# A change to a kernel

A Trainium2 kernel in raw Bass. Each change is traced through the code before it is run; then its result is given, and at the end why.

## The inputs

From the reference program:

~~~python
kernel_name = 'mk_adaln_d1_jaxref_r8_6ee873'
~~~

The reference program's inputs, by name, type and shape:

~~~text
L0_attn_x: float32 [2, 2048, 128]
L0_attn_enc_q: float32 [8, 128, 16]
L0_attn_enc_v: float32 [8, 128, 16]
L0_attn_metric_w1: float32 [128, 64]
L0_attn_metric_b1: float32 [64]
L0_attn_metric_w2: float32 [64, 128]
L0_attn_metric_b2: float32 [128]
L0_attn_base_metric: float32 [8, 16]
L0_attn_hebb_U: float32 [8, 16, 4]
L0_attn_hebb_V: float32 [8, 4, 16]
L0_attn_decoder: float32 [128, 128]
L0_ffn_w_freq_real: float32 [128, 128]
L0_ffn_w_freq_imag: float32 [128, 128]
L0_ffn_bias: float32 [128]
L0_c: float32 [2, 128]
L0_wmod: float32 [128, 768]
~~~

## The kernel

This version passes the check below. Parts that the changes do not touch are left out, as marked.

~~~python
import concourse.bass as bass
from concourse import mybir
from contextlib import ExitStack
F32 = mybir.dt.float32
BF16 = mybir.dt.bfloat16
ALU = mybir.AluOpType
ACT = mybir.ActivationFunctionType
AX = mybir.AxisListType.X
B, T, D = 2, 2048, 128
NH, HD, RANK = 8, 16, 4
WINDOW, TOPK = 64, 32
MLP = 64
P = 128
BLK = P // NH
SPAN = BLK - 1 + WINDOW
GB = 4
GQ = GB * BLK
PAIRS = B * T // P
PB = T // P
PAD = WINDOW
TP = T + PAD
UNIT = 512
UNITS = T // UNIT
UT = UNIT // P
ROUNDS = TOPK // 8
OUTSIDE = -2.0 ** 60
LEFT_OUT = 1024.0
TAKEN = -2.0 ** 100
PQ = P // 4
# ... lines 30 to 45 left out
def build(nc, x, weights, consts, out):
    ctx = ExitStack()
    with ctx:
        def sb(name, shape, dt=F32):
            return ctx.enter_context(nc.sbuf_tensor(name, shape, dt))
        def sem(name):
            return ctx.enter_context(nc.semaphore(name))
        X = sb("X", [P, PAIRS, D])
        CO = sb("CO", [P, CONST_W])
        WE = sb("WE", [P, WEIGHT_W])
        def co(name):
            a, w = CONST_COLS[name]
            return CO[:, a:a + w]
        def we(name):
            a, w = WEIGHT_COLS[name]
            return WE[:, a:a + w]
        ident = co("ident")
        HT = sb("HT", [P, B * TP])
        Q = sb("Q", [P, B * TP])
        Q2 = sb("Q2", [P, B * TP])
# ... lines 66 to 75 left out
        gates = sb("gates", [P, 2, B, D])
        gate_abs = sb("gate_abs", [P, 2, B, D])
        gate_sign = sb("gate_sign", [P, 2, B, D])
        DEC = sb("DEC", [P, B, D])
        R1T = sb("R1T", [P, D])
        R2T = sb("R2T", [P, D])
        FF = sb("FF", [P, B, D])
        FB = sb("FB", [P, B, D])
        UB = sb("UB", [NH * RANK, NH, HD])
        HEB = sb("HEB", [P, NH, HD])
# ... lines 86 to 88 left out
        met = sb("met", [P, 6, B])
        bb = sb("bb", [P, 2])
        eps = sb("eps", [P, 4])
        HM2 = sb("HM2", [P, B, NH])
        QM2 = sb("QM2", [P, B * TP])
        HV = sb("HV", [P, 2, P])
        A = sb("A", [P, 2, GB, NH, BLK])
        S = sb("S", [P, 2, GB, SPAN])
        R = sb("R", [P, 2, GB, SPAN])
        first8 = sb("first8", [P, 2, GB, 8])
        Y = sb("Y", [P, 2, GB, SPAN])
        U = sb("U", [P, 2, GB, SPAN])
        top8 = sb("top8", [P, GB, 8])
        W = sb("W", [P, 2, GB, P])
        WT = sb("WT", [P, 2, GB, NH, BLK])
        V = sb("V", [P, 2, 2, P])
        DEN = sb("DEN", [P, P])
# ... lines 106 to 117 left out
        O = sb("O", [P, P])
        X1 = sb("X1", [P, D])
        stats2 = sb("stats2", [P, 6])
# ... lines 121 to 126 stand in the diff
        bank = [ctx.enter_context(nc.psum_tensor(f"bank{k}", [P, 512], F32)) for k in range(8)]
        pS = [bank[k][:, 0:GB * SPAN].rearrange("p (k j) -> p k j", k=GB) for k in range(2)]
        pW = [bank[2 + k][:, :].rearrange("p (k c) -> p k c", k=GB) for k in range(2)]
        pV = bank[4][:, 0:P]
        pC = bank[5][:, 0:P]
        pD = bank[6][:, 3 * P:4 * P]
# ... lines 133 to 139 stand in the diff
        consts_loaded = [sem(f"consts_loaded{k}") for k in range(2)]
        cleared = sem("cleared")
        act_step = sem("act_step")
# ... lines 143 to 147 left out
        gate_product = sem("gate_product")
# ... lines 149 to 153 left out
        h_ready = sem("h_ready")
        qmm_ready = sem("qmm_ready")
        q_ready = sem("q_ready")
        q2_ready = sem("q2_ready")
        padded = sem("padded")
# ... lines 159 to 163 left out
        metric_ready = sem("metric_ready")
        key_norms_ready = sem("key_norms_ready")
        consts_b_ready = sem("consts_b_ready")
        gate_abs_ready = sem("gate_abs_ready")
        spectrum_product = sem("spectrum_product")
        spectrum_ready = sem("spectrum_ready")
        ff_product = sem("ff_product")
        ub_ready = sem("ub_ready")
        heb_product = sem("heb_product")
        setup_done = sem("setup_done")
        expanded = sem("expanded")
        scores_ready = sem("scores_ready")
        scores_copied = sem("scores_copied")
        first8_ready = sem("first8_ready")
        dist2_ready = sem("dist2_ready")
        chain = sem("chain")
        distance_ready = sem("distance_ready")
        group_taken = sem("group_taken")
        left_out_ready = sem("left_out_ready")
        exponent_ready = sem("exponent_ready")
# ... lines 184 to 194 left out
        den_ready = sem("den_ready")
        lnden_ready = sem("lnden_ready")
        rden_ready = sem("rden_ready")
        cn_ready = sem("cn_ready")
# ... lines 199 to 202 left out
        gate_ready = sem("gate_ready")
# ... lines 204 to 206 left out
        att_ready = sem("att_ready")
        x1_copied = sem("x1_copied")
# ... lines 209 to 214 stand in the diff
        y_ready = sem("y_ready")
        out_ready = sem("out_ready")
        stored = sem("stored")
        LAG = 2
        def need(eng, s, value):
            if not isinstance(value, int) or value > 0:
                eng.wait_ge(s, value)
        def known(k, count):
            return not isinstance(k, int) or 0 <= k < count
        def column(i, u=0):
            return i * P + (i // PB) * PAD + u * GQ
        def run(eng, body):
            for i in range(LAG):
                body(i)
            with eng.Fori(LAG, PAIRS - 1) as i:
# ... lines 230 to 235 stand in the diff
        block = ctx.enter_context(nc.Block())
        @block.sync
        def _(sp):
            for w in range(B * UNITS):
                rows = x[w // UNITS, (w % UNITS) * UNIT:(w % UNITS + 1) * UNIT, :]
                sp.dma_start(X[:, w * UT:(w + 1) * UT, :],
                             rows.rearrange("(k p) d -> p k d", p=P)).then_inc(x_loaded[w], 16)
            def store(i):
                k = i - 2
                if known(k, PAIRS):
# ... lines 246 to 250 left out
        def _(pool):
            g = nc.gpsimd
# ... lines 253 to 270 stand in the diff
                    need(pool, scores_ready, n - 1)
                    q = Q[:, bass.ds(column(i, u), GQ)].rearrange("p (k h t) -> p k h t", k=GB, h=1)
                    m = HM2[:, (i // PB), :].rearrange("p (k h t) -> p k h t", k=1, t=1)
                    g.tensor_tensor(A[:, u], q.to_broadcast([P, GB, NH, BLK]),
                                    m.to_broadcast([P, GB, NH, BLK]), ALU.mult).then_inc(expanded, 1)
            def frame(i, u):
                n = 2 * i + u
                if known(n, 2 * PAIRS):
                    need(pool, v_ready, n - 1)
                    g.tensor_copy(HV[:, u], HT[:, bass.ds(column(i, u), P)]).then_inc(frame_copied, 1)
            def distance(n, u):
                if known(n, 2 * PAIRS):
                    need(pool, first8_ready, n + 1)
                    g.tensor_tensor(Y[:, u], first8[:, u, :, 0:1].to_broadcast([P, GB, SPAN]),
                                    S[:, u], ALU.subtract).then_inc(dist2_ready, 1)
            def exponent(n, u):
                if known(n, 2 * PAIRS):
                    need(pool, left_out_ready, n + 1)
# ... lines 289 to 295 stand in the diff
                                    ALU.subtract).then_inc(newton_step, 1)
# ... lines 297 to 302 stand in the diff
                    need(pool, newton_step, 4 * k + 3)
                    need(pool, heb_ready, k + 1)
                    g.tensor_tensor(CG[:], CR[:], G[:], ALU.add).then_inc(newton_step, 1)
                    need(pool, newton_step, 4 * k + 4)
                    need(pool, att_ready, k)
                    g.tensor_tensor(O[:], CG[:], Q[:, bass.ds(column(k), P)], ALU.mult).then_inc(o_ready, 1)
            def hebbian(k):
                if known(k, PAIRS):
                    need(pool, gate_ready, k + 1)
                    need(pool, qh_copied, k + 1)
                    need(pool, o_ready, k)
                    g.tensor_tensor(G[:], G0[:], QH[:], ALU.mult).then_inc(heb_ready, 1)
            def body(i):
# ... lines 316 to 321 stand in the diff
                exponent(2 * i, 0)
                scaled(i - 1)
                distance(2 * i + 1, 1)
# ... lines 325 to 330 stand in the diff
        @block.scalar
        def _(act):
# ... lines 333 to 335 left out
            act.dma_start(CO[:, 0:early_c], consts[:, 0:early_c]).then_inc(consts_loaded[0], 16)
            act.dma_start(CO[:, early_c:], consts[:, early_c:]).then_inc(consts_loaded[1], 16)
            act.dma_start(WE[:, early_w:], weights[:, early_w:]).then_inc(weights_loaded[1], 16)
            steps = [0]
            def then(ins):
                steps[0] += 1
                ins.then_inc(act_step, 1)
                act.wait_ge(act_step, steps[0])
# ... lines 344 to 346 left out
            a.activation(silu_c[:, 0], we("c_t"), ACT.Exp, scale=-1.0).then_inc(silu_exp_ready, 1)
            def rstd_unit(w):
                tiles = slice(w * UT, (w + 1) * UT)
                act.wait_ge(stats1_ready, w + 1)
                then(a.activation(lnv1[:, tiles], mv1[:, tiles, 1], ACT.Ln, bias=eps[:, 0:1]))
                a.activation(rstd1[:, tiles], lnv1[:, tiles], ACT.Exp, scale=-0.5).then_inc(rstd1_ready, 1)
            def modulated(w):
                b = w // UNITS
                act.wait_ge(xt1_ready, w + 1)
                a.activation(HT[:, unit_cols(w)], bank[w % 2][:, :], ACT.Identity,
                             bias=mod[:, 0, b:b + 1], scale=mod[:, 1, b:b + 1]).then_inc(h_ready, 1)
            def queries(w):
# ... lines 359 to 364 stand in the diff
                             bias=we("b1")[0:MLP, :]).then_inc(hidden_ready, 1)
                a.preload_act_table_set(TABLE)
            def softplus(b):
                act.wait_ge(metric_product, b + 1)
                then(a.activation(met[:, 0, b:b + 1], bank[2][:, 18:19], ACT.Identity, bias=bb[:, 1:2], scale=0.1))
                then(a.activation(met[:, 1, b:b + 1], met[:, 0, b:b + 1], ACT.Abs))
                then(a.activation(met[:, 2, b:b + 1], met[:, 1, b:b + 1], ACT.Exp, scale=-1.0))
                a.activation(met[:, 3, b:b + 1], met[:, 2, b:b + 1], ACT.Ln, bias=1.0).then_inc(softplus_ready, 1)
# ... lines 373 to 375 left out
            act.wait_ge(mod_ready, 1)
            modulated(0)
# ... lines 378 to 397 stand in the diff
                    a.activation(Y[:, u], Y[:, u], ACT.Relu).then_inc(chain, 1)
            def ln_distance(n, u):
                if known(n, 2 * PAIRS):
                    need(act, chain, 2 * n + 1)
                    a.activation(Y[:, u], Y[:, u], ACT.Ln, bias=eps[:, 1:2]).then_inc(chain, 1)
            def distance(n, u):
                if known(n, 2 * PAIRS):
                    need(act, chain, 2 * n + 2)
                    a.activation(Y[:, u], Y[:, u], ACT.Exp, scale=0.5).then_inc(distance_ready, 1)
            def left_out(n, u):
                if known(n, 2 * PAIRS):
                    need(act, group_taken, n + 1)
                    a.activation(U[:, u], R[:, u], ACT.Relu, bias=eps[:, 3:4],
                                 scale=LEFT_OUT / -OUTSIDE).then_inc(left_out_ready, 1)
            def weigh(n, u):
                if known(n, 2 * PAIRS):
# ... lines 414 to 418 left out
                    a.activation(frame, Y[:, u], ACT.Exp, scale=-1.0).then_inc(weights_ready, 1)
            def values(n, u):
                if known(n, 2 * PAIRS):
                    need(act, v_ready, n + 1)
                    need(act, context_ready, n - 1)
                    dst = V[:, u].rearrange("p s (a s2 d) -> p a s s2 d", s2=2, d=HD)
                    for s in range(2):
                        ins = a.activation(dst[:, :, s, s, :],
                                           pV.rearrange("p (a s d) -> p a s d", s=2, d=HD)[:, :, s, :], ACT.Relu)
                    ins.then_inc(v_copied, 1)
            def weights_t(n, u):
                if known(n, 2 * PAIRS):
                    need(act, wt_ready, n + 1)
                    need(act, context_ready, n - 1)
                    a.activation(WT[:, u], pW[u], ACT.Copy).then_inc(wt_copied, 1)
            def denominator(k):
# ... lines 435 to 443 stand in the diff
                    a.activation(LQ[:], pN, ACT.Ln, bias=eps[:, 2:3]).then_inc(lnq_ready, 1)
                    a.activation(QH[:], pH, ACT.Copy, scale=0.1).then_inc(qh_copied, 1)
                    need(act, lnq_ready, k + 1)
                    a.activation(IQ[:], LQ[:], ACT.Exp, scale=-0.5).then_inc(invq_ready, 1)
            def rstd(k):
# ... lines 449 to 456 stand in the diff
                    b = k // PB
                    a.activation(H2[:], pT, ACT.Identity, bias=mod[:, 3, bass.ds(b, 1)],
                                 scale=mod[:, 4, bass.ds(b, 1)]).then_inc(h2_ready, 1)
            def result(k):
                if known(k, PAIRS):
                    need(act, y_ready, k + 1)
                    need(act, stored, 16 * k)
                    a.activation(OUT[:], pY, ACT.Copy).then_inc(out_ready, 1)
            def residual(k):
                if known(k, PAIRS):
                    need(act, att_ready, k + 1)
                    need(act, y_ready, k)
                    a.activation(X1[:], pA, ACT.Copy).then_inc(x1_copied, 1)
            def body(i):
# ... lines 471 to 499 stand in the diff
            v = nc.vector
            steps = [0]
            def then(ins):
                steps[0] += 1
                ins.then_inc(dve_step, 1)
                dve.wait_ge(dve_step, steps[0])
            for c, e in enumerate((1e-5, 1e-8, 1e-18, LEFT_OUT)):
                last = v.memset(eps[:, c:c + 1], e)
            last.then_inc(eps_ready, 1)
            def moments1(w):
                dve.wait_ge(x_loaded[w], 16)
                for k in range(w * UT, (w + 1) * UT):
                    last = v.bn_stats(stats1[:, k], X[:, k])
                then(last)
                for k in range(w * UT, (w + 1) * UT):
                    last = v.bn_aggr(mv1[:, k], stats1[:, k])
                last.then_inc(stats1_ready, 1)
            def normed1(w):
                dve.wait_ge(rstd1_ready, w + 1)
                need(dve, xt1_ready, w - 1)
                for k in range(w * UT, (w + 1) * UT):
                    ins = v.tensor_scalar(XN1[:, w % 2, (k % UT) * P:(k % UT + 1) * P], X[:, k],
                                          mv1[:, k, 0:1], rstd1[:, k:k + 1], ALU.subtract, ALU.mult)
                ins.then_inc(xn1_ready, 1)
            def signal(b):
                dve.wait_ge(q_ready, (b + 1) * UNITS)
                v.tensor_reduce(sig[:, 0, b:b + 1], qsum[:, b:b + 1], AX, ALU.add)
                then(v.tensor_reduce(sig[:, 1, b:b + 1],
                                     Q[:, b * TP:b * TP + T].rearrange("p (n e) -> p n e", e=8)[:, :, 7], AX, ALU.add))
                then(v.tensor_scalar(sig[:, 0, b:b + 1], sig[:, 0, b:b + 1], 1.0 / T, None, ALU.mult))
                v.scalar_tensor_tensor(sig[:, 2, b:b + 1], sig[:, 1, b:b + 1], 0.5 / (T // 8), sig[:, 0, b:b + 1],
                                       ALU.mult, ALU.add).then_inc(signal_ready, 1)
            def metric(b):
                dve.wait_ge(softplus_ready, b + 1)
                then(v.scalar_tensor_tensor(met[:, 4, b:b + 1], met[:, 0, b:b + 1], 0.0, met[:, 3, b:b + 1],
# ... lines 535 to 543 stand in the diff
            then(v.tensor_tensor(silu_c[:, 3], silu_c[:, 2], we("c_t"), ALU.mult))
            for b in range(B):
                last = v.tensor_copy(silu_rows[:, b], silu_c[:, 3, b:b + 1].to_broadcast([P, P]))
            last.then_inc(silu_ready, 1)
            moments1(0)
            dve.wait_ge(mod_product, 1)
            pm = bank[2][:, 0:6 * B].rearrange("p (j b) -> p j b", b=B)
            for j, add in ((0, 0.0), (1, 1.0), (3, 0.0), (4, 1.0)):
                last = v.tensor_scalar(mod[:, j], pm[:, j], add, None, ALU.add)
            last.then_inc(mod_ready, 1)
# ... lines 554 to 559 stand in the diff
                    dve.wait_ge(consts_loaded[1], 16)
                    dve.wait_ge(weights_loaded[1], 16)
                    v.tensor_copy(ident_b[:], ident)
# ... lines 563 to 601 stand in the diff
                for k in range(GB):
# ... lines 603 to 608 stand in the diff
                if r == 0:
                    dve.sem_inc(first8_ready)
            def end_group(n, u):
                if known(n, 2 * PAIRS):
                    dve.wait_ge(marked, (u + 1) * GB * ROUNDS)
                    if u:
                        dve.sem_clear(marked)
                        dve.sem_clear(top8_found)
                    dve.sem_inc(group_taken)
            def normalise(k):
                if known(k, PAIRS):
                    need(dve, rden_ready, k + 1)
                    need(dve, context_ready, 2 * k + 2)
                    v.tensor_tensor(CN[:], pC, RD[:], ALU.mult).then_inc(cn_ready, 1)
            def gate(k):
                if known(k, PAIRS):
                    need(dve, invq_ready, k + 1)
                    need(dve, heb_ready, k)
                    v.scalar_tensor_tensor(G0[:], pN, 0.04, IQ[:], ALU.is_gt, ALU.mult).then_inc(gate_ready, 1)
            def moments(k):
                if known(k, PAIRS):
                    need(dve, x1_copied, k + 1)
                    v.bn_stats(stats2[:], X1[:]).then_inc(stats2_found, 1)
            def moments_out(k):
                if known(k, PAIRS):
# ... lines 634 to 671 stand in the diff
            t = nc.tensor
            pe.wait_ge(weights_loaded[0], 16)
            pe.wait_ge(silu_ready, 1)
            for j in range(6):
                last = t.matmul(bank[2][:, j * B:(j + 1) * B], we("wmod")[:, j * D:(j + 1) * D], silu_c[:, 3],
                                start=True, stop=True)
            last.then_inc(mod_product, 1)
            def gate_rows():
                for n, j in enumerate((2, 5)):
                    for b in range(B):
                        at = (n * B + b) * D
                        last = t.matmul(bank[3][:, at:at + D], silu_rows[:, b], we("wmod")[:, j * D:(j + 1) * D],
                                        start=True, stop=True)
                last.then_inc(gate_product, 1)
            def spectrum():
                pe.wait_ge(consts_loaded[1], 16)
                pe.wait_ge(weights_loaded[1], 16)
                for n, (w0, m0, w1, m1) in enumerate((("w_re", "cos", "w_im", "sin"), ("w_im", "cos", "w_re", "msin"))):
                    o = bank[4][:, n * D:(n + 1) * D]
                    t.matmul(o, we(w0), co(m0), start=True, stop=False)
                    last = t.matmul(o, we(w1), co(m1), start=False, stop=True)
                last.then_inc(spectrum_product, 1)
            def turned(w):
                pe.wait_ge(xn1_ready, w + 1)
                need(pe, h_ready, w - 1)
                for c in range(UT):
                    last = t.transpose(bank[w % 2][:, c * P:(c + 1) * P], XN1[:, w % 2, c * P:(c + 1) * P], ident)
                last.then_inc(xt1_ready, 1)
            def hidden(b):
                pe.wait_ge(signal_ready, b + 1)
                t.matmul(bank[2][0:MLP, 16:17], we("w1"), sig[:, 2, b:b + 1], start=True,
                         stop=True).then_inc(hidden_product, 1)
            def metric(b):
                pe.wait_ge(hidden_ready, b + 1)
                t.matmul(bank[2][:, 18:19], we("w2")[0:MLP, :], mlp[:, b:b + 1], start=True,
                         stop=True).then_inc(metric_product, 1)
# ... lines 708 to 737 stand in the diff
                    need(pe, expanded, n + 1)
                    need(pe, scores_copied, n - 1)
                    own = QM2[:, bass.ds(column(i, u), P)]
                    spans = bass.AP(tensor=own.tensor, offset=own.offset,
                                    ap=[list(own.ap[0]), [BLK, GB], [1, SPAN]])
                    t.matmul(pS[u], co("minus_head"), spans, start=True, stop=False)
                    t.matmul(pS[u], ident_b[:], window_b[:].rearrange("p (k j) -> p k j", k=1).to_broadcast([P, GB, SPAN]),
                             start=False, stop=False)
                    for k in range(GB):
                        keys = bass.ds(column(i, u) + k * BLK, SPAN)
# ... lines 748 to 753 stand in the diff
                    need(pe, v_copied, n)
                    if u == 0:
                        need(pe, out_ready, i - 1)
                    need(pe, frame_copied, n + 1)
                    t.matmul(pV, HV[:, u], we("enc_v"), start=True,
                             stop=True).then_inc(v_ready, 1)
            def weights_t(n, u):
                if known(n, 2 * PAIRS):
                    need(pe, weights_ready, n + 1)
                    need(pe, wt_copied, n - 1)
                    for k in range(GB):
                        last = t.transpose(pW[u][:, k], W[:, u, k], ident)
                    last.then_inc(wt_ready, 1)
            def context(i, u):
# ... lines 768 to 777 stand in the diff
                            last = t.matmul(pD[a * PQ:(a + 1) * PQ, u * GQ:(u + 1) * GQ], ones[:, s, :],
                                            WT[:, u, :, 2 * a + s, :], start=(s == 0), stop=(s == 1))
                    last.then_inc(den_summed, 1)
                    need(pe, v_copied, n + 1)
                    need(pe, cn_ready, i)
                    for a in range(4):
                        for s in range(2):
                            last = t.matmul(pC[a * PQ:(a + 1) * PQ, u * GQ:(u + 1) * GQ], V[:, u, s, a * PQ:(a + 1) * PQ],
                                            WT[:, u, :, 2 * a + s, :], start=(s == 0), stop=(s == 1))
# ... lines 787 to 794 stand in the diff
                    t.matmul(pH, HEB[:].rearrange("p h d -> p (h d)"), Q[:, cols], start=True,
                             stop=True).then_inc(norms_ready, 1)
# ... lines 797 to 802 stand in the diff
                             stop=True).then_inc(att_ready, 1)
# ... lines 804 to 810 stand in the diff
                    b = bass.ds(k // PB, 1)
                    need(pe, x1_copied, k + 1)
                    need(pe, v_copied, min(2 * k + 4, 2 * PAIRS) if isinstance(k, int) else 2 * k + 4)
                    t.matmul(pY, ident, X1[:], start=True, stop=False)
                    t.matmul(pY, co("row0"), FB[:, b].rearrange("p o d -> p (o d)"), start=False, stop=False)
                    need(pe, h2_ready, k + 1)
                    t.matmul(pY, H2[:], FF[:, b].rearrange("p o d -> p (o d)"), start=False,
# ... lines 818 to 829 stand in the diff
                values(i, 0)
                scores(i + 1, 0)
                weights_t(2 * i, 0)
# ... lines 833 to 840 stand in the diff
    c = np.zeros((P, CONST_W), np.float32)
    def put(name, value):
# ... lines 843 to 846 left out
    angle = 2 * np.pi * ((p[:, None] * p[None, :]) % D) / D
# ... lines 848 to 851 left out
    put("cos_n", np.cos(angle) / D)
    put("msin_n", -np.sin(angle) / D)
    put("head", p[:, None] // HD == np.arange(NH)[None, :])
    put("same_head", p[:, None] // HD == p[None, :] // HD)
# ... lines 856 to 890 left out
~~~

## The check

Each version is built for the chip and then run in the instruction-level simulator with its race detector on. The run must end, and the outputs must be finite and agree with the reference within bounds. A version can fail by a data race, a semaphore race, a deadlock, NaN or inf, wrong values, a read of memory that it has not written, or a refusal by the build. The simulator fills memory that was never written with NaN and refuses most reads of bytes that still belong to an earlier tile.

## Change 1, to the kernel above

~~~diff
--- before.py
+++ after.py
@@ -121,6 +121,8 @@
         mv2 = sb("mv2", [P, 2])
         lnv2 = sb("lnv2", [P, 1])
         rstd2 = sb("rstd2", [P, 1])
+        minus_mean = sb("minus_mean", [P, 1])
+        shift2 = sb("shift2", [P, 1])
         XN2 = sb("XN2", [P, D])
         H2 = sb("H2", [P, P])
         OUT = sb("OUT", [P, D])
@@ -133,7 +135,7 @@
         pN = bank[6][:, 0:P]
         pH = bank[6][:, P:2 * P]
         pA = bank[7][:, 0:P]
-        pT = bank[6][:, 2 * P:3 * P]
+        pT = bank[7][:, P:2 * P]
         pY = bank[4][:, P:2 * P]
         x_loaded = [sem(f"x_loaded{w}") for w in range(B * UNITS)]
         weights_loaded = [sem(f"weights_loaded{k}") for k in range(2)]
@@ -209,6 +211,8 @@
         mv2_ready = sem("mv2_ready")
         lnv2_ready = sem("lnv2_ready")
         rstd2_ready = sem("rstd2_ready")
+        minus_mean_ready = sem("minus_mean_ready")
+        shift2_ready = sem("shift2_ready")
         xn2_ready = sem("xn2_ready")
         xt2_ready = sem("xt2_ready")
         h2_ready = sem("h2_ready")
@@ -230,6 +234,7 @@
                 body(i)
             for i in range(PAIRS - 1, PAIRS + LAG):
                 body(i)
+        AHEAD = UNITS + 1
         def unit_cols(w):
             at = (w // UNITS) * TP + (w % UNITS) * UNIT
             return slice(at, at + UNIT)
@@ -253,18 +258,16 @@
             g.memset(W[:], 0.0).then_inc(cleared, 1)
             g.memset(V[:], 0.0).then_inc(cleared, 1)
             g.memset(two[:], 2.0).then_inc(cleared, 1)
-            for b in range(B):
-                for w in range(b * UNITS, (b + 1) * UNITS):
-                    pool.wait_ge(q_ready, w + 1)
-                    g.tensor_tensor(Q2[:, unit_cols(w)], Q[:, unit_cols(w)], Q[:, unit_cols(w)],
-                                    ALU.mult).then_inc(q2_ready, 1)
-                pool.wait_ge(q2_ready, (b + 1) * UNITS)
-                last = b * TP + T
-                for arr in (HT, Q, Q2):
-                    g.tensor_copy(arr[:, last:last + PAD],
-                                  arr[:, last - 1:last].to_broadcast([P, PAD])).then_inc(padded, 1)
-            pool.wait_ge(metric_ready, 1)
-            pool.wait_ge(padded, 3 * B)
+            def squares(w):
+                pool.wait_ge(q_ready, w + 1)
+                g.tensor_tensor(Q2[:, unit_cols(w)], Q[:, unit_cols(w)], Q[:, unit_cols(w)],
+                                ALU.mult).then_inc(q2_ready, 1)
+                if w % UNITS == UNITS - 1:
+                    pool.wait_ge(q2_ready, w + 1)
+                    last = (w // UNITS) * TP + T
+                    for arr in (HT, Q, Q2):
+                        g.tensor_copy(arr[:, last:last + PAD],
+                                      arr[:, last - 1:last].to_broadcast([P, PAD])).then_inc(padded, 1)
             def expand(i, u):
                 n = 2 * i + u
                 if known(n, 2 * PAIRS):
@@ -289,7 +292,7 @@
                     g.tensor_tensor(Y[:, u], Y[:, u], U[:, u], ALU.add).then_inc(exponent_ready, 1)
             def refined(k):
                 if known(k, PAIRS):
-                    need(pool, cn_ready, k + 1)
+                    need(pool, den_ready, k + 1)
                     g.tensor_tensor(ND[:, 0], DEN[:], RD[:], ALU.mult).then_inc(newton_step, 1)
                     need(pool, newton_step, 4 * k + 1)
                     g.tensor_tensor(ND[:, 1], two[:, 0:1].to_broadcast([P, P]), ND[:, 0],
@@ -297,6 +300,7 @@
             def scaled(k):
                 if known(k, PAIRS):
                     need(pool, newton_step, 4 * k + 2)
+                    need(pool, cn_ready, k + 1)
                     g.tensor_tensor(CR[:], CN[:], ND[:, 1], ALU.mult).then_inc(newton_step, 1)
             def gated(k):
                 if known(k, PAIRS):
@@ -316,6 +320,9 @@
                 exponent(2 * i - 1, 1)
                 distance(2 * i, 0)
                 expand(i + 1, 0)
+                if isinstance(i, int) and i == 0:
+                    for w in range(AHEAD, B * UNITS):
+                        squares(w)
                 frame(i, 0)
                 frame(i, 1)
                 refined(i - 1)
@@ -325,6 +332,10 @@
                 gated(i - 1)
                 hebbian(i)
                 expand(i + 1, 1)
+            for w in range(AHEAD):
+                squares(w)
+            pool.wait_ge(metric_ready, 1)
+            pool.wait_ge(cleared, 3)
             expand(0, 0)
             expand(0, 1)
             run(pool, body)
@@ -359,6 +370,10 @@
                 act.wait_ge(qmm_ready, w + 1)
                 a.activation(Q[:, unit_cols(w)], bank[6 + w % 2][:, :], ACT.Relu,
                              accum_out=qsum[:, w // UNITS, w % UNITS:w % UNITS + 1]).then_inc(q_ready, 1)
+            def scores(n, u):
+                if known(n, 2 * PAIRS):
+                    need(act, scores_ready, n + 1)
+                    a.activation(S[:, u], pS[u], ACT.Copy).then_inc(scores_copied, 1)
             def hidden(b):
                 act.wait_ge(hidden_product, b + 1)
                 a.activation(mlp[:, b:b + 1], bank[2][0:MLP, 16:17], ACT.Gelu,
@@ -378,20 +393,18 @@
             for w in range(B * UNITS):
                 if w + 2 < B * UNITS:
                     rstd_unit(w + 2)
+                if w + 1 == B * UNITS - 1:
+                    scores(0, 0)
                 if w + 1 < B * UNITS:
                     modulated(w + 1)
                 queries(w)
-                if w == UNITS + 1:
+                if w == UNITS:
                     act.wait_ge(consts_b_ready, 1)
                     hidden(0)
-                if w == UNITS + 2:
                     softplus(0)
-            act.wait_ge(gate_product, 1)
-            a.activation(gate_abs[:], bank[3][:, :], ACT.Abs).then_inc(gate_abs_ready, 1)
-            def scores(n, u):
-                if known(n, 2 * PAIRS):
-                    need(act, scores_ready, n + 1)
-                    a.activation(S[:, u], pS[u], ACT.Copy).then_inc(scores_copied, 1)
+                if w == UNITS - 1:
+                    act.wait_ge(gate_product, 1)
+                    a.activation(gate_abs[:], bank[3][:, :], ACT.Abs).then_inc(gate_abs_ready, 1)
             def positive(n, u):
                 if known(n, 2 * PAIRS):
                     need(act, dist2_ready, n + 1)
@@ -435,9 +448,9 @@
                 if known(k, PAIRS):
                     need(act, den_summed, 2 * k + 2)
                     a.activation(LD[:], pD, ACT.Ln, bias=eps[:, 1:2]).then_inc(lnden_ready, 1)
-                    a.activation(DEN[:], pD, ACT.Identity, bias=eps[:, 1:2]).then_inc(den_ready, 1)
                     need(act, lnden_ready, k + 1)
                     a.activation(RD[:], LD[:], ACT.Exp, scale=-1.0).then_inc(rden_ready, 1)
+                    a.activation(DEN[:], pD, ACT.Identity, bias=eps[:, 1:2]).then_inc(den_ready, 1)
             def query_norm(k):
                 if known(k, PAIRS):
                     need(act, norms_ready, k + 1)
@@ -449,8 +462,18 @@
                 if known(k, PAIRS):
                     need(act, mv2_ready, k + 1)
                     a.activation(lnv2[:], mv2[:, 1:2], ACT.Ln, bias=eps[:, 0:1]).then_inc(lnv2_ready, 1)
+                    a.activation(minus_mean[:], mv2[:, 0:1], ACT.Copy, scale=-1.0).then_inc(minus_mean_ready, 1)
                     need(act, lnv2_ready, k + 1)
                     a.activation(rstd2[:], lnv2[:], ACT.Exp, scale=-0.5).then_inc(rstd2_ready, 1)
+            def shift(k):
+                if known(k, PAIRS):
+                    need(act, minus_mean_ready, k + 1)
+                    need(act, rstd2_ready, k + 1)
+                    a.activation(shift2[:], minus_mean[:], ACT.Copy, scale=rstd2[:]).then_inc(shift2_ready, 1)
+            def normed(k):
+                if known(k, PAIRS):
+                    need(act, shift2_ready, k + 1)
+                    a.activation(XN2[:], X1[:], ACT.Identity, bias=shift2[:], scale=rstd2[:]).then_inc(xn2_ready, 1)
             def modulate(k):
                 if known(k, PAIRS):
                     need(act, xt2_ready, k + 1)
@@ -471,29 +494,31 @@
                 left_out(2 * i - 1, 1)
                 rstd(i - 2)
                 values(2 * i - 1, 1)
+                shift(i - 2)
                 weigh(2 * i - 1, 1)
+                normed(i - 2)
+                positive(2 * i, 0)
+                weights_t(2 * i - 1, 1)
+                scores(2 * i + 1, 1)
                 modulate(i - 2)
-                weights_t(2 * i - 1, 1)
-                positive(2 * i, 0)
-                scores(2 * i + 1, 1)
+                denominator(i - 1)
+                ln_distance(2 * i, 0)
                 if isinstance(i, int) and i == 0:
                     hidden(1)
                     softplus(1)
-                denominator(i - 1)
-                ln_distance(2 * i, 0)
+                left_out(2 * i, 0)
+                distance(2 * i, 0)
                 result(i - 2)
-                distance(2 * i, 0)
-                left_out(2 * i, 0)
                 query_norm(i)
                 values(2 * i, 0)
                 weigh(2 * i, 0)
                 weights_t(2 * i, 0)
+                scores(2 * i + 2, 0)
                 positive(2 * i + 1, 1)
                 ln_distance(2 * i + 1, 1)
                 residual(i - 1)
-                scores(2 * i + 2, 0)
                 distance(2 * i + 1, 1)
-            scores(0, 0)
+            act.wait_ge(cleared, 2)
             run(act, body)
         @block.vector
         def _(dve):
@@ -535,9 +560,29 @@
                                             ALU.max, ALU.add))
                 v.tensor_scalar(HM2[:, b], co("head"), met[:, 4, b:b + 1], 2.0, ALU.mult,
                                 ALU.mult).then_inc(metric_ready, 1)
+                dve.wait_ge(q2_ready, b * UNITS + 1)
+                key_norms(b, 0, UNIT)
+            def key_norms(b, start, end):
+                part = slice(b * TP + start, b * TP + end)
+                v.tensor_scalar(QM2[:, part], Q2[:, part], met[:, 4, b:b + 1], None,
+                                ALU.mult).then_inc(key_norms_ready, 1)
+            def other_key_norms(b):
                 dve.wait_ge(padded, 3 * (b + 1))
-                v.tensor_scalar(QM2[:, b * TP:(b + 1) * TP], Q2[:, b * TP:(b + 1) * TP],
-                                met[:, 4, b:b + 1], None, ALU.mult).then_inc(key_norms_ready, 1)
+                key_norms(b, UNIT, TP)
+            def matrix_parts():
+                r32 = NH * RANK
+                v.tensor_tensor(
+                    UB[:], we("u_t")[0:r32, :].rearrange("p (h d) -> p h d", h=1).to_broadcast([r32, NH, HD]),
+                    co("head_r")[0:r32, :].rearrange("p (h d) -> p h d", d=1).to_broadcast([r32, NH, HD]),
+                    ALU.mult).then_inc(ub_ready, 1)
+                dve.wait_ge(spectrum_product, 1)
+                v.tensor_copy(R1T[:], bank[4][:, 0:D])
+                v.tensor_copy(R2T[:], bank[4][:, D:2 * D]).then_inc(spectrum_ready, 1)
+                dve.wait_ge(gate_abs_ready, 1)
+                v.tensor_scalar(gate_sign[:], bank[3][:, :].rearrange("p (j b d) -> p j b d", j=2, b=B), 0.0, 2.0,
+                                ALU.is_ge, ALU.mult)
+                then(v.tensor_scalar(gate_abs[:], gate_abs[:], 0.25, None, ALU.max))
+                then(v.scalar_tensor_tensor(gates[:], gate_sign[:], -1.0, gate_abs[:], ALU.add, ALU.mult))
             dve.wait_ge(silu_exp_ready, 1)
             then(v.tensor_scalar(silu_c[:, 1], silu_c[:, 0], 1.0, None, ALU.add))
             then(v.reciprocal(silu_c[:, 2], silu_c[:, 1]))
@@ -554,6 +599,9 @@
             for w in range(B * UNITS):
                 if w + 1 < B * UNITS:
                     moments1(w + 1)
+                if w == B * UNITS - 1:
+                    matrix_parts()
+                    metric(0)
                 normed1(w)
                 if w == 1:
                     dve.wait_ge(consts_loaded[0], 16)
@@ -563,39 +611,24 @@
                     v.tensor_copy(window_b[:], co("window"))
                     v.scalar_tensor_tensor(bb[:, 1:2], we("b2"), 0.1, we("base"), ALU.mult,
                                            ALU.add).then_inc(consts_b_ready, 1)
-                if w == UNITS:
+                if w == UNITS + 1:
                     signal(0)
-            metric(0)
-            signal(1)
-            r32 = NH * RANK
-            v.tensor_tensor(
-                UB[:], we("u_t")[0:r32, :].rearrange("p (h d) -> p h d", h=1).to_broadcast([r32, NH, HD]),
-                co("head_r")[0:r32, :].rearrange("p (h d) -> p h d", d=1).to_broadcast([r32, NH, HD]),
-                ALU.mult).then_inc(ub_ready, 1)
-            dve.wait_ge(spectrum_product, 1)
-            v.tensor_copy(R1T[:], bank[4][:, 0:D])
-            v.tensor_copy(R2T[:], bank[4][:, D:2 * D]).then_inc(spectrum_ready, 1)
-            dve.wait_ge(gate_abs_ready, 1)
-            v.tensor_scalar(gate_sign[:], bank[3][:, :].rearrange("p (j b d) -> p j b d", j=2, b=B), 0.0, 2.0,
-                            ALU.is_ge, ALU.mult)
-            then(v.tensor_scalar(gate_abs[:], gate_abs[:], 0.25, None, ALU.max))
-            then(v.scalar_tensor_tensor(gates[:], gate_sign[:], -1.0, gate_abs[:], ALU.add, ALU.mult))
-            for b in range(B):
-                v.tensor_tensor(DEC[:, b], we("decoder"), gates[:, 0, b], ALU.mult)
-                v.tensor_tensor(FB[:, b], we("bias"), gates[:, 1, b], ALU.mult)
-            dve.wait_ge(cleared, 3)
-            dve.wait_ge(ff_product, 2)
-            for b in range(B):
-                v.tensor_tensor(FF[:, b], bank[5][:, 0:D], gates[:, 1, b], ALU.mult)
-            dve.wait_ge(heb_product, 1)
-            v.tensor_tensor(HEB[:], bank[6][:, 0:HD].rearrange("p (h d) -> p h d", h=1).to_broadcast([P, NH, HD]),
-                            co("head").rearrange("p (h d) -> p h d", d=1).to_broadcast([P, NH, HD]),
-                            ALU.mult).then_inc(setup_done, 1)
+            other_key_norms(0)
+            def fold():
+                for b in range(B):
+                    v.tensor_tensor(DEC[:, b], we("decoder"), gates[:, 0, b], ALU.mult)
+                    v.tensor_tensor(FB[:, b], we("bias"), gates[:, 1, b], ALU.mult)
+                dve.wait_ge(ff_product, 2)
+                for b in range(B):
+                    v.tensor_tensor(FF[:, b], bank[5][:, 0:D], gates[:, 1, b], ALU.mult)
+                dve.wait_ge(heb_product, 1)
+                v.tensor_tensor(HEB[:], bank[5][:, D:D + HD].rearrange("p (h d) -> p h d", h=1).to_broadcast([P, NH, HD]),
+                                co("head").rearrange("p (h d) -> p h d", d=1).to_broadcast([P, NH, HD]),
+                                ALU.mult).then_inc(setup_done, 1)
             def group_ready(n):
                 if known(n, 2 * PAIRS):
                     need(dve, scores_copied, n + 1)
-                    need(dve, dist2_ready, n - 1)
-            def take8(r, u):
+            def take8(r, u, between=None):
                 src = R if r else S
                 found = top8 if r else first8[:, u]
                 before = u * GB * ROUNDS
@@ -603,6 +636,8 @@
                     if r:
                         dve.wait_ge(marked, before + GB * (r - 1) + k + 1)
                     v.max(found[:, k], src[:, u, k]).then_inc(top8_found, 1)
+                if between is not None:
+                    moments_out(between)
                 for k in range(GB):
                     dve.wait_ge(top8_found, before + GB * r + k + 1)
                     v.match_replace(R[:, u, k], found[:, k], src[:, u, k], TAKEN).then_inc(marked, 1)
@@ -634,38 +669,42 @@
                     dve.wait_ge(stats2_found, 1)
                     v.bn_aggr(mv2[:], stats2[:]).then_inc(mv2_ready, 1)
                     dve.sem_clear(stats2_found)
-            def normed(k):
-                if known(k, PAIRS):
-                    need(dve, rstd2_ready, k + 1)
-                    v.tensor_scalar(XN2[:], X1[:], mv2[:, 0:1], rstd2[:], ALU.subtract,
-                                    ALU.mult).then_inc(xn2_ready, 1)
             def body(i):
                 n = 2 * i
                 more = known(i, PAIRS)
                 group_ready(n)
                 moments(i - 2)
                 end_group(n - 1, 1)
-                moments_out(i - 2)
                 if more:
-                    take8(0, 0)
-                normed(i - 2)
+                    take8(0, 0, i - 2)
+                else:
+                    moments_out(i - 2)
                 if more:
                     take8(1, 0)
                 if isinstance(i, int) and i == 1:
                     metric(1)
+                    other_key_norms(1)
                 if more:
                     take8(2, 0)
+                if isinstance(i, int) and i == 0:
+                    fold()
+                if more:
                     take8(3, 0)
+                if isinstance(i, int) and i == 0:
+                    signal(1)
+                end_group(n, 0)
                 group_ready(n + 1)
                 normalise(i - 1)
-                end_group(n, 0)
                 if more:
                     take8(0, 1)
                     take8(1, 1)
-                gate(i)
+                if not (isinstance(i, int) and i == 0):
+                    gate(i)
                 if more:
                     take8(2, 1)
                     take8(3, 1)
+                if isinstance(i, int) and i == 0:
+                    gate(0)
             run(dve, body)
         @block.tensor
         def _(pe):
@@ -708,30 +747,11 @@
             def matrices():
                 pe.wait_ge(ub_ready, 1)
                 r32 = NH * RANK
-                t.matmul(bank[6][:, 0:HD], UB[:].rearrange("p h d -> p (h d)"), we("v")[0:r32, :],
+                t.matmul(bank[5][:, D:D + HD], UB[:].rearrange("p h d -> p (h d)"), we("v")[0:r32, :],
                          start=True, stop=True).then_inc(heb_product, 1)
                 pe.wait_ge(spectrum_ready, 1)
                 t.matmul(bank[5][:, 0:D], R1T[:], co("cos_n"), start=True, stop=False).then_inc(ff_product, 1)
                 t.matmul(bank[5][:, 0:D], R2T[:], co("msin_n"), start=False, stop=True).then_inc(ff_product, 1)
-            pe.wait_ge(consts_loaded[0], 16)
-            turned(0)
-            for w in range(B * UNITS):
-                if w + 1 < B * UNITS:
-                    turned(w + 1)
-                pe.wait_ge(h_ready, w + 1)
-                need(pe, q_ready, w - 1)
-                t.matmul(bank[6 + w % 2][:, :], we("enc_q"), HT[:, unit_cols(w)],
-                         start=True, stop=True).then_inc(qmm_ready, 1)
-                if w == 1:
-                    gate_rows()
-                if w == 2:
-                    spectrum()
-                if w == UNITS + 1:
-                    hidden(0)
-                if w == UNITS + 2:
-                    metric(0)
-            pe.wait_ge(key_norms_ready, 1)
-            pe.wait_ge(q_ready, B * UNITS)
             def scores(i, u):
                 n = 2 * i + u
                 if known(n, 2 * PAIRS):
@@ -748,6 +768,26 @@
                         last = t.matmul(pS[u][:, k], A[:, u, k].rearrange("p h t -> p (h t)"), Q[:, keys],
                                         start=False, stop=(k == GB - 1))
                     last.then_inc(scores_ready, 1)
+            pe.wait_ge(consts_loaded[0], 16)
+            turned(0)
+            for w in range(B * UNITS):
+                if w + 1 == B * UNITS - 1:
+                    pe.wait_ge(h_ready, w + 1)
+                    pe.wait_ge(key_norms_ready, 1)
+                    scores(0, 0)
+                if w + 1 < B * UNITS:
+                    turned(w + 1)
+                pe.wait_ge(h_ready, w + 1)
+                need(pe, q_ready, w - 1)
+                t.matmul(bank[6 + w % 2][:, :], we("enc_q"), HT[:, unit_cols(w)],
+                         start=True, stop=True).then_inc(qmm_ready, 1)
+                if w == 1:
+                    gate_rows()
+                if w == 2:
+                    spectrum()
+                if w == UNITS:
+                    hidden(0)
+                    metric(0)
             def values(i, u):
                 n = 2 * i + u
                 if known(n, 2 * PAIRS):
@@ -768,10 +808,7 @@
                 n = 2 * i + u
                 if known(n, 2 * PAIRS):
                     need(pe, wt_copied, n + 1)
-                    if u == 0:
-                        need(pe, gate_ready, i + 1)
-                    else:
-                        need(pe, h2_ready, i - 1)
+                    need(pe, gate_ready, i + 1)
                     ones = co("parity").rearrange("p (s c) -> p s c", s=2)
                     for a in range(4):
                         for s in range(2):
@@ -787,8 +824,7 @@
                     last.then_inc(context_ready, 1)
             def norms(k):
                 if known(k, PAIRS):
-                    need(pe, h2_ready, k - 1)
-                    need(pe, rden_ready, k)
+                    need(pe, den_ready, k)
                     need(pe, heb_ready, k)
                     cols = bass.ds(column(k), P)
                     t.matmul(pN, co("same_head"), Q2[:, cols], start=True, stop=True)
@@ -797,6 +833,7 @@
             def attention(k):
                 if known(k, PAIRS):
                     need(pe, x1_copied, k)
+                    need(pe, h2_ready, k - 1)
                     t.matmul(pA, ident, X[:, bass.ds(k, 1), :].rearrange("p o d -> p (o d)"), start=True, stop=False)
                     need(pe, o_ready, k + 1)
                     t.matmul(pA, O[:], DEC[:, bass.ds(k // PB, 1)].rearrange("p o d -> p (o d)"), start=False,
@@ -804,7 +841,6 @@
             def normed_t(k):
                 if known(k, PAIRS):
                     need(pe, xn2_ready, k + 1)
-                    need(pe, gate_ready, min(k + 2, PAIRS) if isinstance(k, int) else k + 2)
                     t.transpose(pT, XN2[:], ident).then_inc(xt2_ready, 1)
             def feed_forward(k):
                 if known(k, PAIRS):
@@ -818,12 +854,16 @@
                              stop=True).then_inc(y_ready, 1)
             def body(i):
                 values(i - 1, 1)
+                if isinstance(i, int) and i == 1:
+                    pe.wait_ge(key_norms_ready, 2)
                 scores(i, 1)
                 if isinstance(i, int) and i == 0:
                     hidden(1)
                     metric(1)
+                    pe.wait_ge(q_ready, B * UNITS)
+                    pe.wait_ge(setup_done, 1)
+                weights_t(2 * i - 1, 1)
                 normed_t(i - 2)
-                weights_t(2 * i - 1, 1)
                 context(i - 1, 1)
                 feed_forward(i - 2)
                 norms(i)
@@ -833,8 +873,6 @@
                 attention(i - 1)
                 context(i, 0)
             matrices()
-            scores(0, 0)
-            pe.wait_ge(setup_done, 1)
             run(pe, body)
 def _constants():
     import numpy as np
~~~

### Trace

1. The diff in order.
   - New `minus_mean`, `shift2` ([P,1]) and their semaphores; `pT` moves from bank 6 to bank 7.
   - `AHEAD` = 5; the Pool squares become `squares(w)`, 0..4 before the loop and 5..7 in body 0.
   - `refined` waits `den_ready`, `scaled` waits `cn_ready`; Pool waits `cleared` 3.
   - ACT: `scores` is defined earlier and `scores(0, 0)` is called inside the unit loop; `hidden(0)`/`softplus(0)` and `gate_abs` move earlier; `DEN` comes after `RD`.
   - ACT gains `shift` and `normed` (XN2 moves from DVE to ACT); its body is reordered; ACT waits `cleared` 2.
   - DVE: key norms split in two, `matrix_parts` and `fold`, the `dist2_ready` wait removed, `moments_out` inside `take8`, `end_group(n, 0)` earlier, `gate(0)` late.
   - PE: HEB product goes to bank 5, `scores(0, 0)` is placed at w = 6, and the waits of `context`, `norms`, `attention`, `normed_t` change.

2. Does the early `scores(0, 0)` deadlock? At w = 6 PE waits `h_ready` 7 (ACT `modulated(6)`, in its w = 5 trip), `key_norms_ready` 1 and `expanded` 1. Pool needs `q_ready` 5 and `metric_ready` 1. DVE `metric(0)` runs at w = 7 ahead of `normed1(7)` and needs `softplus_ready` 1, which ACT gives at w = 4 from `signal(0)`, run by DVE at w = 5. That in turn needs `q_ready` 4 and `xn1` work up to unit 5; ACT `rstd_unit(6)` needs `moments1(6)`, also before `signal(0)`. The chain ends, so no cycle.

3. Bank 0 at that point: `turned(6)` filled it and `h_ready` 7 says ACT has read it. `turned(7)` uses bank 1, and `scores(0, 1)` follows `h_ready` 8. The span columns stop at 48 + 79 = 127, below UNIT = 512, so the first key-norm part covers them. `key_norms_ready` 2 in PE body 1 covers the rest of batch 0, and `padded` 3 lies behind it. Batch 1 is written in DVE body 1; PE reaches it at pair 16, ordered through `group_taken` and `scores_copied`.

4. HEB in bank 5: it is written at columns 128..143 before the FF group starts. The Trainium skill's PSUM page says a starting matmul clears bits, not data, so HEB survives. `fold` waits `ff_product` 2 and `heb_product` 1; PE waits `setup_done` before the first `context`, which writes `pC`.

5. `pT` in bank 7 beside `pA`: could `attention(i - 1)` write while ACT `modulate(i - 2)` reads? Its own wait is only `h2_ready` i-2, but `feed_forward(i - 2)` earlier in the same PE body waits `h2_ready` i-1. Closed. `normed_t(i - 2)` follows `xn2_ready`, behind the residual copy of that pair.

6. XN2 on ACT: `shift` waits `minus_mean_ready` and `rstd2_ready`; `normed` waits `shift2_ready`; the result is X1·rstd − mean·rstd. X1 is behind `mv2_ready`, which follows `x1_copied`. XN2 reuse is behind `xt2_ready`, waited in `modulate`. The new operands are [P,1] in SBUF, written before they are read.

7. Removed `dist2_ready` wait on DVE: can `take8` overwrite `first8[:, u]` while Pool `distance(n - 2)` reads it? `group_ready(n)` waits `scores_copied` n+1. On ACT, `scores(2 * i + 2, 0)` follows `positive(2 * i, 0)`, which waits `dist2_ready` 2i+1. For u = 1, `positive(2 * i - 1, 1)` of the previous body waits 2i. Covered.

8. `norms(i)` waits `den_ready` i, so ACT's last read of `pD` in bank 6 is over; `heb_ready` i covers `pN` and `pH`. `context(i, 0)` waits `gate_ready` i+1. `refined` reads RD and DEN: `den_ready` is now incremented after RD on ACT, whose queue the skill calls strict FIFO. Those lines close.

9. The ACT body swap. Before, the order for u = 0 was `distance(2 * i, 0)` and then `left_out(2 * i, 0)`. Now `left_out(2 * i, 0)` comes first, then `distance(2 * i, 0)`. Who relied on the old order? Pool `exponent(n, u)` does only `need(pool, left_out_ready, n + 1)` and then `g.tensor_tensor(Y[:, u], Y[:, u], U[:, u], ALU.add)`. The hunk starting at line 289 begins with that add, and line 288 is the wait, so no line is hidden between them.

10. `distance` on ACT is `a.activation(Y[:, u], Y[:, u], ACT.Exp, scale=0.5).then_inc(distance_ready, 1)`. It writes the same `Y[:, u]` and waits only `need(act, chain, 2 * n + 2)`. Nothing in `exponent` waits `distance_ready`.

11. First trip, i = 0, n = 0. ACT: `ln_distance(0, 0)` raises `chain` to 2, `hidden(1)`, `softplus(1)`, then `left_out(0, 0)` raises `left_out_ready` to 1, then Exp on `Y[:, 0]`. Pool: after `frame(0, 1)`, `exponent(0, 0)` waits `left_out_ready` 1 and reads and writes `Y[:, 0]`. Both follow the same increment and neither waits for the other.

12. Could another Pool wait supply the order? Before `exponent(2 * i, 0)` in the Pool body stand `exponent(2 * i - 1, 1)` (`left_out_ready` 2i), `distance(2 * i, 0)` (`first8_ready`), `expand` (`scores_ready`), in body 0 `squares` (`q_ready`), the frames (`v_ready`), `refined(i - 1)` (`den_ready` i, raised before `ln_distance(2 * i, 0)`). All precede the ACT Exp. A middle trip, i = 10, n = 20: `left_out_ready` 21 releases Pool while the Exp is issued next. The last, i = 31, n = 62, is the same. For u = 1, `left_out(2 * i - 1, 1)` stands in the next body after `distance(2 * i - 1, 1)`, so only u = 0 loses its order.

13. Weighing: startup, bank moves and the new normalisation hold on the printed lines. The swap leaves ACT's in-place Exp and Pool's in-place add on `Y[:, 0]` unordered in every pair, from the first. Wrong values could follow, but the race detector is expected to stop the run first with an unordered access to Y in SBUF.

Verdict before the run: it fails with a data race (chance of passing: 4 in 100).

### Result

The version failed with a data race.

~~~text
RaceCondition: Single-core race (core 0)
READ(Y) without proper synchronization with prior op WRITE(Y) which is Activation instruction #54, but this READ is only synchronized with Activation instructions through #53.
Prior Instruction I-442 : ACT Activation wait:S[chain]>=2 out=[dt.float32@Y_set:[[632, 128], [1, 316]]] in=[dt.float32@Y_set:[[632, 128], [1, 316]], 0, 0.5, 0] func=ActivationFunctionType.Exp  update:S[distance_ready]++1
Current Instruction I-126 :  PL TensorTensor wait:S[left_out_ready]>=1 out=[dt.float32@Y_set:[[632, 128], [1, 316]]] in=[dt.float32@Y_set:[[632, 128], [1, 316]], dt.float32@U_set:[[632, 128], [1, 316]]] op=AluOpType.add  update:S[exponent_ready]++1
~~~

## Trying a fix

Steps 9 to 12 found it: I-442 is the Exp of `distance(0, 0)`, Activation #54; I-126 is the add of `exponent(0, 0)`, whose `left_out_ready` 1 proves only #53. The add needs both results, so a `distance_ready` wait there keeps the new ACT order and serves both halves.

~~~diff
--- before.py
+++ after.py
@@ -290,4 +290,5 @@
                 if known(n, 2 * PAIRS):
                     need(pool, left_out_ready, n + 1)
+                    need(pool, distance_ready, n + 1)
                     g.tensor_tensor(Y[:, u], Y[:, u], U[:, u], ALU.add).then_inc(exponent_ready, 1)
             def refined(k):
~~~

ACT increments `distance_ready` once per group in group order, so n + 1 names exactly the Exp of group n. That Exp waits only on `chain` 2n + 2, which needs nothing from `exponent(n, u)`, so no cycle arises. The count ends at 64, and later increments follow the counted ones on ACT. The remaining risk is a second fault in the large rearrangement that this early stop hid. Chance of passing: 84 in 100.

The patched version passed the check.

The run confirms the added wait: Pool's add now waits for the Exp of its group, and no hidden second fault showed; the patched version was not run on a chip. The patch cures the fault and keeps the new ACT order. It gives up only the overlap of Exp and add on one buffer, which was the fault. For u = 1 the wait adds no order. Putting `distance(2 * i, 0)` back before `left_out(2 * i, 0)` would also order them.

## Why change 1 failed

A wait covers only the instruction that raises the semaphore and what is ordered before it. ACT's queue is strict FIFO, as step 8 notes, so before the change `left_out_ready` also covered the Exp issued ahead of `left_out`.

A chip could be harmed too: the Trainium skill's architecture page calls unsynced concurrent access to one memory a real hazard, and the add may read Y before the Exp or be overwritten by it (not run).

The trace in hindsight. The forecast was right. Steps 9 to 11 decided it: the swap, the single wait in `exponent`, and the trace through pair 0, which reaches the same two instructions and the same semaphore as the message. Step 12 ruled out other Pool waits as cover, and rightly confined the loss to u = 0.

The patched version keeps the startup placement of `scores(0, 0)`, the bank 5 and bank 7 moves, the ACT normalisation and the removed `dist2_ready` wait, and it passed the check with them in the simulator; on a chip they are not run.

To carry over. When two operations are swapped on an in-order queue, list every consumer that waits on one's semaphore but also touches the other's buffer, since the old issue order may have been its only protection.
